# A change to a kernel

A Trainium2 kernel in raw Bass. Each change is traced through the code before it is run; then its result is given, and at the end why.

## The inputs

From the reference program:

~~~python
kernel_name = 'mk_gnn_preln_d2_gnn_r16_3212a0'
~~~

The reference program's inputs, by name, type and shape:

~~~text
x: float32 [6250, 16]
src: int32 [206250]
dst: int32 [206250]
edge_attr_16: float32 [206250, 16]
edge_type_230: int32 [206250]
L0_gnn_rel_weight: float32 [230, 16, 16]
L0_gnn_loop_weight: float32 [16, 16]
L0_gnn_rel_emb: float32 [230, 16]
L1_gnn_W_msg: float32 [16, 256]
L1_gnn_b_msg: float32 [256]
L1_gnn_W_attn: float32 [16, 256]
L1_gnn_b_attn: float32 [256]
~~~

## The kernel

This version passes the check below. Parts that the changes do not touch are left out, as marked.

~~~python
from contextlib import ExitStack
import concourse.bass as bass
from concourse import mybir
F32 = mybir.dt.float32
BF16 = mybir.dt.bfloat16
I32 = mybir.dt.int32
I16 = mybir.dt.int16
U32 = mybir.dt.uint32
ALU = mybir.AluOpType
ACT = mybir.ActivationFunctionType
AX = mybir.AxisListType
ds = bass.ds
N, D, E, R = 6250, 16, 206250, 230
PN = 125
C = N // PN
GP = 128
GC = -(-N // GP)
LASTP = N - (GC - 1) * GP
IO = D * D
BLK = 6
NBW = 8
S = BLK * NBW
# ... lines 23 to 28 stand in the diff
WCH = 512
NW = 9 * WCH
KE = 6 * D + 4
HI, MID, LO = 0, 3 * D, 5 * D
RING = 3
RO = R * D
PIECE = RO // 8
ROW = 110
NROW = E // ROW
# ... lines 38 to 46 stand in the diff
EPS = 1e-6
MIN_NORM = 1e-10
BALL = 1e-5
LN_EPS = 1e-5
def build(nc, x, src, dst, efeat, etype, relw, loopw, relemb, wmsg, bmsg, wattn, battn, out, scratch):
    table_d, srcp_d, pairp_d, _, h2_d, first_d, info_d = scratch
    ef6_d = nc.dram_tensor("ef6", ((E + S) * KE,), BF16, kind="Internal").ap()
    ctx = ExitStack()
    with ctx:
        def sb(name, shape, dt=F32):
            return ctx.enter_context(nc.sbuf_tensor(name, shape, dt))
        def sem(name):
            return ctx.enter_context(nc.semaphore(name))
# ... lines 60 to 63 left out
        score = arena[0:GP, :].rearrange("p (q s c) -> p q s c", q=2, c=IO)
# ... lines 65 to 80 left out
        efc = at(0, 2 * CHR * D).rearrange("p (q r d) -> p q r d", q=2, d=D)
# ... lines 82 to 88 left out
        prod = stage[0:GP, 0:RING * BLK * IO]
        o2 = RING * BLK * IO
        efrow = stage[0:GP, o2:o2 + S * KE // 2].bitcast(BF16)
        efs = efrow.rearrange("p (s k) -> p s k", k=KE)
        o2 += S * KE // 2
        efT = stage[0:KE, o2:o2 + S * GP].bitcast(BF16).rearrange("k (q s n) -> k q s n", q=2, n=GP)
        tabgn = stage[127:128, o2:o2 + NW // 2].bitcast(I16)
# ... lines 96 to 104 left out
        sq = work[0:GP, 0:S * D].rearrange("p (s d) -> p s d", d=D)
        sl = work[0:GP, S * D:S * D + 6 * S].rearrange("p (j s) -> p j s", s=S)
# ... lines 107 to 116 stand in the diff
        pair_sb = et_sb
        carry = efraw[:, 0, 0:2 * IO]
        wst = sb("wst", [KE, 2 * IO], BF16)
        info = sb("info", [GP, GC + 1, INFO])
# ... lines 121 to 123 left out
        tabs = sb("tabs", [128, NW], I16)
        ident = sb("ident", [128, 128])
        identb = sb("identb", [128, 128], BF16)
        tri = sb("tri", [PN, PN])
        ones = sb("ones", [GP, GP])
        zero = sb("zero", [1, 512], BF16)
# ... lines 130 to 135 left out
        iotaf = sb("iotaf", [GP, NV])
# ... lines 137 to 147 left out
        npair = sb("npair", [GP, 1], I32)
        nrm = sb("nrm", [GP, 8, C])
# ... lines 150 to 168 stand in the diff
        orow = sb("orow", [GP, 2, D])
        oidx = sb("oidx", [GP, 2], I32)
        ft = sb("ft", [GP, D])
# ... lines 172 to 177 stand in the diff
                 "cls_ready cls_ps pair_ready pair_out srcp_out pad_out efc_in0 efc_in1 ef6_split ef6_out0 ef6_out1 "
                 "loop_ready rhi_done rres_done rmid_done rsplit relw6_in rec_ready info_dram info_in deg_T plan_col plan_ps "
# ... lines 180 to 186 stand in the diff
        tgath, hgath = (m["tg0"], m["tg1"]), (m["hg0"], m["hg1"])
        block = ctx.enter_context(nc.Block())
        def bc(v, n):
            return v.unsqueeze(len(v.shape)).to_broadcast(list(v.shape) + [n])
        def steps(eng):
# ... lines 192 to 199 stand in the diff
        def _(sp):
            sp.dma_start(rec[:, :, 0:D], x.rearrange("(p c) d -> p c d", p=PN)).then_inc(m["x_in"], 16)
            sp.dma_start(dst_sb, dst.rearrange("(p e) -> p e", p=PN)).then_inc(m["dst_in"], 16)
            sp.wait_ge(m["wzero"], 1)
            sp.dma_start(relW[0:D, 0:RO].rearrange("i (r o) -> i r o", o=D), relw.rearrange("r i o -> i r o")).then_inc(m["relw_in"], 16)
            sp.dma_start(relW[D:D + 1, 0:RO], relemb.rearrange("(a r) o -> a (r o)", a=1)).then_inc(m["relw_in"], 16)
            sp.dma_start(relW[0:D, RO:RO + D], loopw).then_inc(m["relw_in"], 16)
            sp.dma_start(src_sb, src.rearrange("(p e) -> p e", p=PN)).then_inc(m["edges_in"], 16)
            sp.dma_start(et_sb, etype.rearrange("(p e) -> p e", p=PN)).then_inc(m["edges_in"], 16)
            for j, (wt, bias) in enumerate(((wattn, battn), (wmsg, bmsg))):
                sp.dma_start(wraw[0:D, j * IO:(j + 1) * IO], wt).then_inc(m["wraw_in"], 16)
                sp.dma_start(wraw[D:D + 1, j * IO:(j + 1) * IO], bias.rearrange("(a c) -> a c", a=1)).then_inc(m["wraw_in"], 16)
            sp.wait_ge(m["rsplit"], 1)
# ... lines 213 to 223 left out
            rows = table_d.rearrange("(p c r) d -> p c (r d)", p=PN, c=C)
            with sp.Fori(0, C // 2) as t:
                for j in range(2):
                    sp.wait_ge(m["tbl_sb"], t * 8 + (4 * j + 4 + 2))
# ... lines 228 to 230 left out
            sp.wait_ge(m["wsplit"], 1)
            for j, part in enumerate((0, 1, 2, 0, 1, 0)):
                sp.dma_start(wst[j * D:(j + 1) * D, :], wparts[0:D, part, :]).then_inc(m["wts_in"], 16)
            for part in range(3):
                sp.dma_start(wst[6 * D + part:6 * D + part + 1, :], wparts[D:D + 1, part, :]).then_inc(m["wts_in"], 16)
            sp.dma_start(wst[KE - 1:KE, :], urow[:]).then_inc(m["wts_in"], 16)
            sp.wait_ge(m["wts_in"], 16 * 10)
            sp.wait_ge(m["tbl_out0"], 2 * 16 * (C // 2))
# ... lines 239 to 256 stand in the diff
            for j in range(2):
                sp.wait_ge(m[f"ef6_out{j}"], 16 * (ECH // 2))
        @block.gpsimd
        def _(pool):
            pool.memset(ident[:], 0.0).then_inc(m["init"], 1)
# ... lines 262 to 274 left out
            for c in range(C + 1):
                pool.indirect_dma_start(out=dstblk[:, c, :], out_offset=None, in_=dst.rearrange("(r w) -> r w", w=ROW),
                                        in_offset=bass.IndirectOffsetOnAxis(ap=rowi[:, c:c + 1].bitcast(U32), axis=0)).then_inc(m["rows_in"], 16)
# ... lines 278 to 291 left out
            pairs = pool.value_load(npair[0:1, 0:1], min_val=(GC + 1) // 2, max_val=NW // 2 - 2)
# ... lines 293 to 296 left out
            cum = [pool.alloc_register("cumP0"), pool.alloc_register("cumP1")]
            for r in cum:
                pool.reg_mov(r, 0)
            def pair_block(w, q):
                pool.wait_ge(m["bst_ready"], w + 1)
                pool.sem_inc(m["passed"], 1)
                pool.indirect_dma_start(out=blkidx[:, q, :], out_offset=None, in_=pairp_d.rearrange("(e a) -> e a", a=1),
                                        in_offset=bass.IndirectOffsetOnAxis(ap=bst[:, q:q + 1].bitcast(U32), axis=0)).then_inc(m["blk_in"], 16)
            def gather(rows, idx, q, b, n, done):
                for s in range(b * n, (b + 1) * n):
                    pool.indirect_dma_start(out=gath[:, q, s, :], out_offset=None, in_=rows,
                                            in_offset=bass.IndirectOffsetOnAxis(ap=idx[:, q, s:s + 1].bitcast(U32), axis=0)).then_inc(done[q], 16)
            pair_block(0, 0)
# ... lines 310 to 383 stand in the diff
                w = pool.snap(sent)
                pool.wait_ge(m["fin"], w + 1)
                pool.sem_inc(m["passed"], 1)
                with pool.If(w > 0):
                    pool.wait_ge(m["out_done"], w * 16)
                    pool.sem_inc(m["passed"], 1)
# ... lines 390 to 441 stand in the diff
        @block.tensor
        def _(pe):
            pe.wait_ge(m["const"], 2)
            pe.wait_ge(m["htan_ready"], 1)
            for t in range((C + 7) // 8):
                if t >= 3:
                    pe.wait_ge(m["hT_sb"], t - 2)
                for j in range(min(8, C - 8 * t)):
                    last = nc.tensor.transpose(psTb[0:KT, t % 3, j, 0:PN], htan6[:, 8 * t + j, :, :].rearrange("p j k -> p (j k)"),
                                               identb[0:PN, 0:PN])
                last.then_inc(m["hT_ps"], 1)
# ... lines 453 to 476 left out
            nc.tensor.matmul(psT[0:GP, 8, 0:1], ones[0:GC, :], col[:, 2:3], start=True, stop=True).then_inc(m["plan_ps"], 1)
            pe.wait_ge(m["plan_col"], 2)
            pairs, nstep = steps(pe)
            with pe.Fori(0, nstep) as t:
                pe.wait_ge(m["win_hot"], t + 1)
                for j, rhs in ((0, winhot), (1, winhot), (2, winrel)):
                    last = nc.tensor.matmul(psT[0:GP, 4 * j:4 * j + 4, :].rearrange("p a n -> p (a n)"), lhs[:, j, :],
                                            rhs, start=True, stop=True)
                last.then_inc(m["win_ps"], 1)
            pe.wait_ge(m["win_ready"], 16)
            pe.wait_ge(m["wts_in"], 16 * 10)
# ... lines 488 to 500 stand in the diff
                    last = nc.tensor.matmul(psW[0:GP, h % 2, j * IO:(j + 1) * IO], efT[:, q, h * HALF + j, 0:GP],
                                            wst[:, c0:c0 + IO], start=True, stop=True)
                last.then_inc(m["w_ready"], 1)
            def exp_sums(q, h):
                for s in range(h * HALF, (h + 1) * HALF):
                    nc.tensor.matmul(psS[0:GP, 0:IO], ident[0:GP, 0:GP], score[:, q, s, :], start=False, stop=False)
            def prod_sums(h):
# ... lines 508 to 525 stand in the diff
                        else:
                            with pe.If(nh > h):
                                weights(0, q, h, tb * 4)
# ... lines 529 to 540 stand in the diff
                                weights(IO, q, h, tb * 4 + nb * 2)
# ... lines 542 to 547 stand in the diff
                            with pe.If(nh > 2 * b + 1):
                                prod_sums(2 * b + 1)
                            nc.tensor.matmul(psS[0:GP, IO:2 * IO], zero[:, 0:GP], zero[:, 0:IO], start=False,
                                             stop=False).then_inc(m["q_free"], 1)
                    pe.reg_add(cumb, cumb, nb)
                    pe.reg_mov(nhp, nh)
            prev = pe.snap(nhp)
# ... lines 555 to 561 stand in the diff
            nc.scalar.activation(nrm[0:PN, 1, :], nrm[0:PN, 0, :], ACT.Sqrt).then_inc(m["std_ready"], 1)
            act.wait_ge(m["var_ready"], 2)
            nc.scalar.activation(nrm[0:PN, 1, :], nrm[0:PN, 0, :], ACT.Sqrt).then_inc(m["std_ready"], 1)
            act.wait_ge(m["relw_in"], 16 * 3)
            nc.scalar.copy(rparts[:, 0, :], relW).then_inc(m["rhi_done"], 1)
            act.wait_ge(m["rres_done"], 1)
            nc.scalar.copy(rparts[:, 1, :], relW).then_inc(m["rmid_done"], 1)
            for t in range((C + 7) // 8):
                n = min(8, C - 8 * t)
                act.wait_ge(m["hT_ps"], t + 1)
                nc.scalar.copy(hT6[:, 8 * t:8 * t + n, 0:PN], psTb[0:KT, t % 3, 0:n, 0:PN]).then_inc(m["hT_sb"], 1)
# ... lines 573 to 576 left out
                        act.sem_inc(m["passed"], 1)
# ... lines 578 to 592 left out
            pairs = act.value_load(npair[0:1, 0:1], min_val=(GC + 1) // 2, max_val=NW // 2 - 2)
            with act.Fori(0, pairs) as i:
                for q in range(2):
# ... lines 596 to 599 left out
                    nc.scalar.activation(sl[:, 3, :], sl[:, 2, :], ACT.Tanh, scale=SQC).then_inc(m["th_ready"], 1)
            act.wait_ge(m["hnorm"], 1)
            nc.scalar.activation(nrm[:, 1, 0:GC], nrm[:, 0, 0:GC], ACT.Sqrt).then_inc(m["hnorm_out"], 1)
            act.wait_ge(m["hnorm"], 2)
# ... lines 604 to 650 stand in the diff
            V.memset(urow[:, 0:IO], -BIG)
            V.memset(urow[:, IO:2 * IO], 0.0)
            V.memset(pad1[:], 1.0)
            V.memset(gath[:], 0.0)
            V.memset(zero[:], 0.0)
            V.memset(ones[:], 1.0)
# ... lines 657 to 662 stand in the diff
            V.drain().then_inc(m["pads_ready"], 1)
# ... lines 664 to 666 left out
            def tt(o, a, b, op):
                V.tensor_tensor(o, a, b, op)
                V.drain()
            def ts(o, a, s1, s2, op0, op1=None):
                if op1 is None:
                    V.tensor_scalar(o, a, s1, None, op0)
                else:
                    V.tensor_scalar(o, a, s1, s2, op0, op1)
                V.drain()
# ... lines 676 to 793 left out
            def ceil_div(o, i, n):
                ts(o, i, 1.0, None, ALU.max)
                ts(o, o, (n - 1) / 2.0, 1.0 / n, ALU.add, ALU.mult)
                ts(o, o, MAGIC, None, ALU.add)
                ts(o, o, -MAGIC, None, ALU.add)
# ... lines 799 to 818 left out
            V.tensor_scalar(info[:, :, 2 * D + 3], info[:, :, 2 * D + 1], 1.0, None, ALU.min)
            ts(col[:, 5:6], nodeid[0:GC, 0:1], 1.0 / C, None, ALU.mult)
# ... lines 821 to 827 stand in the diff
            pairs, nstep = steps(dve)
            with dve.Fori(0, nstep) as t:
# ... lines 830 to 837 left out
                pg, pn, pr = (psT[0:GP, 4 * j:4 * j + 4, :].rearrange("p a n -> p (a n)") for j in range(3))
# ... lines 839 to 848 stand in the diff
            start = info[:, :, 2 * D]
            deg = info[:, :, 2 * D + 1]
            def window_start(w, q, done):
                g, _ = window(dve, w)
# ... lines 853 to 861 stand in the diff
            for r in cum:
                dve.reg_mov(r, 0)
            def split_chunk(t, j):
                dve.wait_ge(m[f"efc_in{j}"], t * 16 + 16)
# ... lines 866 to 870 left out
                V.tensor_copy(ef6[:, j, :, MID:LO].rearrange("p r (t d) -> p r t d", d=D),
                              efres.unsqueeze(2).to_broadcast([PN, CHR, 2, D]))
# ... lines 873 to 899 stand in the diff
                    dve.wait_ge(m["th_ready"], k + 1)
# ... lines 901 to 923 left out
                            dve.sem_inc(m["passed"], 1)
                        split_chunk(i, q)
            dve.wait_ge(m["blk_in"], pairs * 32 + 16)
            dve.sem_inc(m["passed"], 1)
            A, B, T = gtmp(0), gtmp(1), gtmp(2)
# ... lines 929 to 971 left out
            tt(xnew[:, 0:GC, :], X0, T, ALU.add)
# ... lines 973 to 993 stand in the diff
                row_sum(ft[:], ratio.rearrange("p (i o) -> p o i", o=D))
                g = dve.snap(gprev, min_val=0, max_val=GC)
                V.scalar_tensor_tensor(orow[:, q, :], ft[:], info[:, ds(g, 1), 2 * D + 3],
                                       xnew[:, ds(g, 1), :].rearrange("p a d -> p (a d)"), ALU.mult, ALU.add)
                V.tensor_copy(oidx[:, q:q + 1], nidx[:, ds(g, 1)])
                V.drain().then_inc(m["fin"], 1)
            def row_free():
# ... lines 1001 to 1012 stand in the diff
                    dve.reg_add(cum[q], cum[q], nh)
                    dve.wait_ge(hgath[q], dve.snap(cum[q]) * (16 * HALF))
                    def times_h(dst_ap, b, s, at0, free=1):
                        dve.wait_ge(m["w_ready"], at0 + (s + 1))
                        hb = gath[:, q, ds(b * BLK + HALF * s, HALF), :]
                        V.tensor_tensor(dst_ap.rearrange("p s (i o) -> p s i o", o=D),
                                        psW[0:GP, s, 0:HALF * IO].rearrange("p (s i o) -> p s i o", i=D, o=D),
                                        bc(hb, D), ALU.mult).then_inc(m["w_free"], free)
# ... lines 1021 to 1027 left out
                    with dve.Fori(2, nh // 2) as b:
                        scores(b)
                        V.tensor_tensor(macc, macc, score[:, q, ds(b * BLK, BLK), :], ALU.max)
# ... lines 1031 to 1044 stand in the diff
                        finish(0, k, k + 1)
                    else:
                        with dve.If(i > 1):
# ... lines 1048 to 1079 stand in the diff
    import numpy as _np
    import concourse.bacc as _bacc
# ... lines 1082 to 1089 left out
    scratch = [nc.dram_tensor(n, s, t, kind="Internal").ap() for n, s, t in (
# ... lines 1091 to 1095 left out
~~~

## The check

Each version is built for the chip and then run in the instruction-level simulator with its race detector on. The run must end, and the outputs must be finite and agree with the reference within bounds. A version can fail by a data race, a semaphore race, a deadlock, NaN or inf, wrong values, a read of memory that it has not written, or a refusal by the build. The simulator fills memory that was never written with NaN and refuses most reads of bytes that still belong to an earlier tile.

## Change 1, to the kernel above

~~~diff
--- before.py
+++ after.py
@@ -23,6 +23,8 @@
 MINB = 3
 HALF = BLK // 2
 NHW, MINH = 2 * NBW, 2 * MINB
+GSTEP = 64
+MINS = MINH * HALF
 NV = 128
 KT = 6 * (D + 1)
 TSTEP = 19
@@ -38,9 +40,8 @@
 RPP = NROW // PN
 EPP = E // PN
 INFO = 2 * D + 4
-ERP = E // PN
 ECH = 50
-CHR = ERP // ECH
+CHR = E // PN // ECH
 BIG = 2.0 ** 120
 CURV = 0.01
 SQC = 0.1
@@ -107,10 +108,7 @@
         macc = work[0:GP, 0:BLK * IO].rearrange("p (s c) -> p s c", c=IO)
         def col256(j, n=1):
             return work[0:GP, BLK * IO + j * IO:BLK * IO + (j + n) * IO]
-        mold, ratio = col256(0), col256(1)
-        total = col256(2, 2)
-        mnew, diff = col256(4), col256(5)
-        cfac = col256(8, 2).rearrange("p (q c) -> p q c", q=2)
+        mold, ratio, diff, cfac = (col256(j) for j in range(4))
         gath = sb("gath", [GP, 2, S, D])
         efraw = sb("efraw", [GP, 2, max(S * D, EPP // 2)])
         et_sb = efraw[0:PN, :, :].rearrange("p q n -> p (q n)")[:, 0:EPP].bitcast(I32)
@@ -150,19 +148,13 @@
         bstf = sb("bstf", [GP, 2])
         bst = sb("bst", [GP, 2], I32)
         rem = sb("rem", [GP, 2])
-        keep = sb("keep", [GP, 2])
-        keepbig = sb("keepbig", [GP, 2])
         blkidx = sb("blkidx", [GP, 2, S], I32)
         hidx = sb("hidx", [GP, 2, S], I32)
         valid = sb("valid", [GP, 2, S])
         wv = work[0:GP, 0:2 * WCH].rearrange("p (a n) -> p a n", a=2)
-        winst = sb("winst", [GP, 2, 2])
-        winno = sb("winno", [GP, 2])
-        evalid = sb("evalid", [GP, S], I32)
         ebst = sb("ebst", [GP, 2], I32)
-        erem = sb("erem", [GP, 2])
-        ekeep = sb("ekeep", [GP, 2])
-        ekeepbig = sb("ekeepbig", [GP, 2])
+        ebstf, eover, erem, efresh, ekeep, ekeepbig = (sb(n, [GP, 2]) for n in ("ebstf", "eover", "erem", "efresh", "ekeep", "ekeepbig"))
+        minus_e = sb("minus_e", [GP, 1])
         npad = sb("npad", [GP, 1])
         lsum = sb("lsum", [GP, 1])
         nsum = sb("nsum", [GP, D])
@@ -172,6 +164,7 @@
         psW = ctx.enter_context(nc.psum_tensor("psW", [128, 2, 1024], F32))
         psS = ctx.enter_context(nc.psum_tensor("psS", [128, 512], F32))
         psT = ctx.enter_context(nc.psum_tensor("psT", [128, 12, 128], F32))
+        mnew = psT[0:GP, 8:10, :].rearrange("p a n -> p (a n)")
         psTb = psT[:, :, :].rearrange("p a n -> p (a n)").bitcast(BF16).rearrange("p (t s n) -> p t s n", t=3, n=128)
         names = ("x_in dst_in edges_in relw_in wts_in wzero pads_ready const var_ready std_ready htan_ready hT_ps hT_sb "
                  "srcp_ready tbl_ps tbl_sb tbl_out0 tbl_out1 firsts_ready firsts_dram firstrow_in rows_ready rows_in "
@@ -180,7 +173,7 @@
                  "win_ready win_hot win_ps "
                  "passed tab_ready wraw_in wsplit win_iota loop_n loop_t "
                  "bst_ready blk_in tg0 tg1 l0_math n2_ready th_ready hnorm hnorm_out h2_ready h2_out "
-                 "keep_ready src_in ef_in valid_in mold_ready tot_done carry_done "
+                 "start_ready src_in0 src_in1 ef_in idx_ready valid_in mold_ready m0_ready "
                  "hg0 hg1 h_free efT_ps efT_sb w_ready w_free d_ready c_ready "
                  "sub_done exp_done q_ready q_free sum_done sum_read fin out_done init").split()
         m = {n: sem("s_" + n) for n in names}
@@ -192,8 +185,11 @@
             n = eng.value_load(npair[0:1, 0:1], min_val=(GC + 1) // 2, max_val=NW // 2 - 2)
             return n, (2 * n + 2) // WCH + 1
         def window(eng, k):
-            v = eng.value_load(tabgn[:, ds(k, 1)], min_val=0, max_val=GC * NHW + NHW - 1)
-            return v // NHW, v % NHW + 1
+            v = eng.value_load(tabgn[:, ds(k, 1)], min_val=0, max_val=GC * GSTEP + GSTEP - 1)
+            return v // GSTEP, (v % GSTEP) // 4 + 1
+        def window_slots(eng, k):
+            v = eng.value_load(tabgn[:, ds(k, 1)], min_val=0, max_val=GC * GSTEP + GSTEP - 1)
+            return v // GSTEP, (v % GSTEP) // 4 * HALF + v % 4 + 1
         def blocks(nh):
             return (nh + 1) // 2
         @block.sync
@@ -239,18 +235,17 @@
             sp.wait_ge(m["tbl_out1"], 2 * 16 * (C // 2))
             efrows = efeat.rearrange("(p c r) d -> p c (r d)", p=PN, c=ECH)
             ef6rows = ef6_d[0:E * KE].rearrange("(p c n) -> p c n", p=PN, c=ECH)
-            def chunk_in(c, j):
-                sp.dma_start(efc[:, j, :, :].rearrange("p r d -> p (r d)"), efrows[:, c, :]).then_inc(m[f"efc_in{j}"], 16)
-            for j in range(2):
-                chunk_in(j, j)
+            def chunk_in(rows, j):
+                sp.dma_start(efc[:, j, :, :].rearrange("p r d -> p (r d)"), rows).then_inc(m[f"efc_in{j}"], 16)
             def chunk_out(rows, j):
                 sp.dma_start(rows, ef6[:, j, :, :].rearrange("p r k -> p (r k)")).then_inc(m[f"ef6_out{j}"], 16)
+            for j in range(2):
+                chunk_in(efrows[:, j, :], j)
             with sp.Fori(0, ECH // 2 - 1) as t:
                 for j in range(2):
                     sp.wait_ge(m["ef6_split"], t * 2 + (j + 1))
                     chunk_out(ef6rows[:, ds(2 * t + j, 1), :].rearrange("p a n -> p (a n)"), j)
-                    sp.dma_start(efc[:, j, :, :].rearrange("p r d -> p (r d)"),
-                                 efrows[:, ds(2 * t + (j + 2), 1), :].rearrange("p a n -> p (a n)")).then_inc(m[f"efc_in{j}"], 16)
+                    chunk_in(efrows[:, ds(2 * t + (j + 2), 1), :].rearrange("p a n -> p (a n)"), j)
             for j in range(2):
                 sp.wait_ge(m["ef6_split"], ECH - 1 + j)
                 chunk_out(ef6rows[:, ECH - 2 + j, :], j)
@@ -310,74 +305,45 @@
             with pool.Fori(0, pairs) as i:
                 for q in range(2):
                     k = 2 * i + q
-                    _, nh = window(pool, k)
+                    _, ns = window_slots(pool, k)
                     pool.wait_ge(m["blk_in"], 16 * k + 16)
                     pool.wait_ge(m["l0_math"], k + 1)
                     pool.sem_inc(m["passed"], 1)
-                    for b in range(MINH):
-                        gather(table_d, blkidx, q, b, HALF, tgath)
+                    for b in range(MINS):
+                        gather(table_d, blkidx, q, b, 1, tgath)
                     if q:
-                        pool.wait_ge(tgath[0], pool.snap(cum[0]) * (16 * HALF))
+                        pool.wait_ge(tgath[0], pool.snap(cum[0]) * 16)
                         pool.sem_inc(m["passed"], 1)
                     else:
                         with pool.If(i > 0):
-                            pool.wait_ge(tgath[1], pool.snap(cum[1]) * (16 * HALF))
+                            pool.wait_ge(tgath[1], pool.snap(cum[1]) * 16)
                             pool.sem_inc(m["passed"], 1)
                     pair_block(k + 1, 1 - q)
-                    for b in range(MINH, NHW):
-                        with pool.If(nh > b):
-                            gather(table_d, blkidx, q, b, HALF, tgath)
-                    pool.reg_add(cum[q], cum[q], nh)
+                    with ExitStack() as deeper:
+                        for b in range(MINS, S):
+                            deeper.enter_context(pool.If(ns > b))
+                            gather(table_d, blkidx, q, b, 1, tgath)
+                    pool.reg_add(cum[q], cum[q], ns)
             pool.wait_ge(m["blk_in"], pairs * 32 + 16)
             pool.sem_inc(m["passed"], 1)
             pool.wait_ge(m["srcp_out"], 16)
             pool.wait_ge(m["ef6_out0"], 16 * (ECH // 2))
             pool.wait_ge(m["ef6_out1"], 16 * (ECH // 2))
-            G = nc.gpsimd
-            def edge_start(w, q):
-                g, _ = window(pool, w)
-                G.tensor_copy(winst[:, q, :].unsqueeze(1), info[:, ds(g, 1), 2 * D:2 * D + 2])
-                G.tensor_copy(winno[:, q:q + 1], tabs[0:GP, ds(w, 1)])
-                G.drain()
-                G.tensor_scalar(erem[:, q:q + 1], winno[:, q:q + 1], -float(S), winst[:, q, 1:2], ALU.mult, ALU.add)
-                G.tensor_scalar(winst[:, q, 0:1], winno[:, q:q + 1], float(S), winst[:, q, 0:1], ALU.mult, ALU.add)
-                G.tensor_scalar(ekeep[:, q:q + 1], winno[:, q:q + 1], 1.0, None, ALU.min)
-                G.drain()
-                G.tensor_scalar(ekeepbig[:, q:q + 1], ekeep[:, q:q + 1], -1.0, 2.0 * BIG, ALU.add, ALU.mult)
-                G.tensor_scalar(ebst[:, q:q + 1], winst[:, q, 0:1], float(E), None, ALU.min)
-                G.drain().then_inc(m["keep_ready"], 1)
             def src_block(q):
                 pool.indirect_dma_start(out=blkidx[:, q, :], out_offset=None, in_=srcp_d.rearrange("(e a) -> e a", a=1),
-                                        in_offset=bass.IndirectOffsetOnAxis(ap=ebst[:, q:q + 1].bitcast(U32), axis=0)).then_inc(m["src_in"], 16)
+                                        in_offset=bass.IndirectOffsetOnAxis(ap=ebst[:, q:q + 1].bitcast(U32), axis=0)).then_inc(m[f"src_in{q}"], 16)
             def edge_rows(q):
                 pool.indirect_dma_start(out=efrow, out_offset=None, in_=ef6_d.rearrange("(e k) -> e k", k=KE),
                                         in_offset=bass.IndirectOffsetOnAxis(ap=ebst[:, q:q + 1].bitcast(U32), axis=0)).then_inc(m["ef_in"], 16)
-            def edge_ids(w, q):
-                pool.wait_ge(m["src_in"], 16 * w + 16)
-                pool.sem_inc(m["passed"], 1)
-                G.tensor_scalar(evalid[:], iotaf[:, 0:S], erem[:, q:q + 1], None, ALU.is_lt)
-                G.drain()
-                G.tensor_tensor(hidx[:, q, :], blkidx[:, q, :], evalid[:], ALU.mult)
-                G.drain()
-            def edge_valid(w, q):
-                pool.wait_ge(m["ef_in"], 16 * w + 16)
-                pool.sem_inc(m["passed"], 1)
-                G.tensor_scalar(efs[:, :, KE - 1], iotaf[:, 0:S], erem[:, q:q + 1], None, ALU.is_ge)
-                G.drain().then_inc(m["valid_in"], 1)
-            def carry_over(w, q):
-                pool.wait_ge(m["tot_done"], w + 1)
-                pool.wait_ge(m["c_ready"], w + 1)
-                G.tensor_tensor(carry.rearrange("p (a c) -> p a c", a=2), total.rearrange("p (a c) -> p a c", a=2),
-                                cfac[:, q, :].unsqueeze(1).to_broadcast([GP, 2, IO]), ALU.mult).then_inc(m["carry_done"], 1)
-            edge_start(0, 0)
+            pool.wait_ge(m["start_ready"], 1)
             src_block(0)
             edge_rows(0)
+            pool.wait_ge(m["start_ready"], 2)
+            src_block(1)
             pool.wait_ge(m["h2_ready"], 1)
             for c in range(GC):
                 pool.indirect_dma_start(out=h2_d, out_offset=bass.IndirectOffsetOnAxis(ap=nidx1[:, c:c + 1].bitcast(U32), axis=0),
                                         in_=h2[:, c, :], in_offset=None, bounds_check=N, oob_is_err=False).then_inc(m["h2_out"], 16)
-            edge_ids(0, 0)
-            edge_valid(0, 0)
             sent = pool.alloc_register("sent")
             pool.reg_mov(sent, 0)
             def scatter(q):
@@ -390,52 +356,35 @@
                 pool.indirect_dma_start(out=out, out_offset=bass.IndirectOffsetOnAxis(ap=oidx[:, q:q + 1].bitcast(U32), axis=0),
                                         in_=orow[:, q, :], in_offset=None, bounds_check=N - 1, oob_is_err=False).then_inc(m["out_done"], 16)
                 pool.reg_add(sent, sent, 1)
-            for r in cum:
-                pool.reg_mov(r, 0)
+            def next_ids(w, q):
+                pool.wait_ge(m["start_ready"], w + 1)
+                pool.sem_inc(m["passed"], 1)
+                src_block(q)
             pool.wait_ge(m["h2_out"], 16 * GC)
             with pool.Fori(0, pairs) as i:
                 for q in range(2):
                     k = 2 * i + q
                     _, nh = window(pool, k)
+                    pool.wait_ge(m["idx_ready"], k + 1)
                     pool.wait_ge(m["h_free"], k + 1)
                     pool.sem_inc(m["passed"], 1)
                     for b in range(MINH):
                         gather(h2_d, hidx, q, b, HALF, hgath)
                         if b == 1:
-                            pool.wait_ge(m["mold_ready"], k + 1)
-                            pool.sem_inc(m["passed"], 1)
-                            edge_start(k + 1, 1 - q)
-                            src_block(1 - q)
-                        if b == 2:
                             if q:
-                                edge_valid(k, q)
+                                next_ids(k + 1, 0)
                             else:
                                 with pool.If(i > 0):
-                                    edge_valid(k, q)
+                                    next_ids(k + 1, 1)
                     for b in range(MINH, NHW):
                         with pool.If(nh > b):
                             gather(h2_d, hidx, q, b, HALF, hgath)
-                    if q:
-                        pool.wait_ge(hgath[0], pool.snap(cum[0]) * (16 * HALF))
-                        pool.sem_inc(m["passed"], 1)
-                    else:
-                        with pool.If(i > 0):
-                            pool.wait_ge(hgath[1], pool.snap(cum[1]) * (16 * HALF))
-                            pool.sem_inc(m["passed"], 1)
-                    pool.reg_add(cum[q], cum[q], nh)
-                    edge_ids(k + 1, 1 - q)
                     pool.wait_ge(m["efT_ps"], k * (S // 8) + (S // 8))
                     pool.sem_inc(m["passed"], 1)
                     edge_rows(1 - q)
-                    if q:
-                        carry_over(k - 1, 0)
-                    else:
-                        with pool.If(i > 0):
-                            carry_over(k - 1, 1)
                     with pool.If(i > 0):
                         scatter(q)
-            edge_valid(2 * pairs, 0)
-            carry_over(2 * pairs - 1, 1)
+            next_ids(2 * pairs + 1, 1)
             for q in range(2):
                 scatter(q)
             pool.wait_ge(m["out_done"], pairs * 32)
@@ -488,13 +437,11 @@
             cumb, nhp = pe.alloc_register("cumBp"), pe.alloc_register("nhPrev")
             pe.reg_mov(cumb, 0)
             pe.reg_mov(nhp, 0)
-            def transposes(w):
-                pe.wait_ge(m["valid_in"], w + 1)
-                for t in range(S // 8):
-                    pe.wait_ge(m["efT_sb"], w * (S // 8) + (t + 1))
-                    for j in range(8):
-                        last = nc.tensor.transpose(psTb[0:KE, t % 3, j, 0:GP], efs[:, 8 * t + j, :], identb[0:GP, 0:GP])
-                    last.then_inc(m["efT_ps"], 1)
+            def transposes(w, t):
+                pe.wait_ge(m["efT_sb"], w * (S // 8) + (t + 1))
+                for j in range(8):
+                    last = nc.tensor.transpose(psTb[0:KE, t % 2, j, 0:GP], efs[:, 8 * t + j, :], identb[0:GP, 0:GP])
+                last.then_inc(m["efT_ps"], 1)
             def weights(c0, q, h, at0):
                 pe.wait_ge(m["w_free"], at0 + (h + 1))
                 for j in range(HALF):
@@ -508,18 +455,18 @@
                 for s in range(HALF):
                     c0 = (h % (2 * RING) * HALF + s) * IO
                     nc.tensor.matmul(psS[0:GP, IO:2 * IO], ident[0:GP, 0:GP], prod[:, c0:c0 + IO], start=False, stop=False)
-            def close_sums(w):
-                pe.wait_ge(m["carry_done"], w + 1)
-                nc.tensor.matmul(psS[0:GP, :], ident[0:GP, 0:GP], carry, start=False, stop=False)
+            def close_sums():
                 nc.tensor.matmul(psS[0:GP, :], zero[:, 0:GP], zero[:], start=False, stop=True).then_inc(m["sum_done"], 1)
-            transposes(0)
+            pe.wait_ge(m["valid_in"], 1)
+            for t in range(S // 8):
+                transposes(0, t)
             with pe.Fori(0, pairs) as i:
                 for q in range(2):
                     k = 2 * i + q
                     _, nh = window(pe, k)
                     nb = blocks(nh)
                     tb, prev = pe.snap(cumb), pe.snap(nhp)
-                    pe.wait_ge(m["efT_sb"], k * (S // 8) + (S // 8 + 3))
+                    pe.wait_ge(m["efT_sb"], k * (S // 8) + (S // 8 + 2))
                     for h in range(NHW):
                         if h < MINH:
                             weights(0, q, h, tb * 4)
@@ -529,12 +476,14 @@
                         with pe.If(prev > h):
                             exp_sums(1 - q, h)
                     with pe.If(prev > 0):
-                        close_sums(k - 1)
+                        close_sums()
                     for h in range(2):
                         weights(IO, q, h, tb * 4 + nb * 2)
-                    transposes(k + 1)
-                    pe.wait_ge(m["tot_done"], k + 1)
-                    nc.tensor.matmul(psS[0:GP, :], zero[:, 0:GP], zero[:], start=True, stop=False)
+                    pe.wait_ge(m["valid_in"], k + 2)
+                    for t in range(2):
+                        transposes(k + 1, t)
+                    pe.wait_ge(m["sum_read"], k + 1)
+                    nc.tensor.matmul(psS[0:GP, :], ident[0:GP, 0:GP], carry, start=True, stop=False)
                     for b in range(NBW):
                         for h in range(2 * b + 2, min(2 * b + 4, NHW)):
                             if h < MINH:
@@ -542,6 +491,8 @@
                             else:
                                 with pe.If(nh > h):
                                     weights(IO, q, h, tb * 4 + nb * 2)
+                        if b + 2 < S // 8:
+                            transposes(k + 1, b + 2)
                         with pe.If(nb > b):
                             pe.wait_ge(m["q_ready"], tb + (b + 1))
                             prod_sums(2 * b)
@@ -555,7 +506,7 @@
             for h in range(NHW):
                 with pe.If(prev > h):
                     exp_sums(1, h)
-            close_sums(2 * pairs - 1)
+            close_sums()
         @block.scalar
         def _(act):
             act.wait_ge(m["var_ready"], 1)
@@ -604,47 +555,62 @@
             nc.scalar.activation(nrm[:, 1, 0:GC], nrm[:, 0, 0:GC], ACT.Sqrt).then_inc(m["hnorm_out"], 1)
             act.wait_ge(m["hnorm"], 3)
             nc.scalar.activation(nrm[:, 1, 0:GC], nrm[:, 0, 0:GC], ACT.Sqrt).then_inc(m["hnorm_out"], 1)
+            def edge_start(w, q):
+                g, _ = window(act, w)
+                n = tabs[0:GP, ds(w, 1)]
+                one = ones[0:GP, 0:1]
+                A = nc.scalar
+                A.activation(ebstf[:, q:q + 1], n, ACT.Identity, bias=info[:, ds(g, 1), 2 * D], scale=float(S))
+                A.activation(erem[:, q:q + 1], n, ACT.Identity, bias=info[:, ds(g, 1), 2 * D + 1], scale=-float(S))
+                A.activation(efresh[:, q:q + 1], n, ACT.Relu, bias=one, scale=-1.0)
+                A.drain()
+                A.activation(eover[:, q:q + 1], ebstf[:, q:q + 1], ACT.Relu, bias=minus_e[:], scale=1.0)
+                A.activation(ekeep[:, q:q + 1], efresh[:, q:q + 1], ACT.Identity, bias=one, scale=-1.0)
+                A.mul(ekeepbig[:, q:q + 1], efresh[:, q:q + 1], -2.0 * BIG)
+                A.drain()
+                A.activation(ebst[:, q:q + 1], eover[:, q:q + 1], ACT.Identity, bias=ebstf[:, q:q + 1], scale=-1.0)
+                A.drain().then_inc(m["start_ready"], 1)
+            def copy_T(w, q, t):
+                act.wait_ge(m["efT_ps"], w * (S // 8) + (t + 1))
+                nc.scalar.copy(efT[:, q, 8 * t:8 * t + 8, 0:GP], psTb[0:KE, t % 2, :, 0:GP]).then_inc(m["efT_sb"], 1)
+            def exps(v):
+                nc.scalar.activation(v, v, ACT.Exp).then_inc(m["exp_done"], 1)
+            for w in range(2):
+                edge_start(w, w)
             cumb = act.alloc_register("cumBa")
             act.reg_mov(cumb, 0)
-            def copies(w, q):
-                for t in range(S // 8):
-                    act.wait_ge(m["efT_ps"], w * (S // 8) + (t + 1))
-                    nc.scalar.copy(efT[:, q, 8 * t:8 * t + 8, 0:GP], psTb[0:KE, t % 3, :, 0:GP]).then_inc(m["efT_sb"], 1)
-            act.wait_ge(m["d_ready"], 1)
-            copies(0, 0)
+            for t in range(S // 8):
+                copy_T(0, 0, t)
+            act.wait_ge(m["m0_ready"], 1)
             with act.Fori(0, pairs) as i:
                 for q in range(2):
                     k = 2 * i + q
-                    act.wait_ge(m["keep_ready"], k + 1)
                     nc.scalar.activation(mold, mnew, ACT.Identity, bias=ekeepbig[:, q:q + 1],
                                          scale=ekeep[:, q:q + 1]).then_inc(m["mold_ready"], 1)
+                    nc.scalar.drain()
+                    edge_start(k + 2, q)
                     _, nh = window(act, k)
-                    nb = blocks(nh)
                     tb = act.snap(cumb)
-                    act.wait_ge(m["d_ready"], k + 2)
-                    nc.scalar.activation(cfac[:, q, :], diff, ACT.Exp).then_inc(m["c_ready"], 1)
-                    if q:
-                        act.wait_ge(m["sum_read"], k + 1)
-                        nc.scalar.copy(total, psS[0:GP, :]).then_inc(m["tot_done"], 1)
-                    else:
-                        with act.If(i > 0):
-                            act.wait_ge(m["sum_read"], k + 1)
-                            nc.scalar.copy(total, psS[0:GP, :]).then_inc(m["tot_done"], 1)
-                    copies(k + 1, 1 - q)
-                    with act.Fori(0, nh // 2) as b:
-                        act.wait_ge(m["sub_done"], tb + b + 1)
-                        v = score[:, q, ds(b * BLK, BLK), :]
-                        nc.scalar.activation(v, v, ACT.Exp).then_inc(m["exp_done"], 1)
+                    act.wait_ge(m["d_ready"], k + 1)
+                    nc.scalar.activation(cfac, diff, ACT.Exp).then_inc(m["c_ready"], 1)
+                    for b in range(NBW):
+                        if b < MINB:
+                            act.wait_ge(m["sub_done"], tb + (b + 1))
+                            exps(score[:, q, b * BLK:(b + 1) * BLK, :])
+                        else:
+                            with act.If(nh > 2 * b + 1):
+                                act.wait_ge(m["sub_done"], tb + (b + 1))
+                                exps(score[:, q, b * BLK:(b + 1) * BLK, :])
+                        if b < S // 8:
+                            copy_T(k + 1, 1 - q, b)
                     with act.If(nh % 2 > 0):
-                        act.wait_ge(m["sub_done"], tb + nb)
-                        v = score[:, q, ds((nh - 1) // 2 * BLK, HALF), :]
-                        nc.scalar.activation(v, v, ACT.Exp).then_inc(m["exp_done"], 1)
-                    act.reg_add(cumb, cumb, nb)
+                        act.wait_ge(m["sub_done"], tb + blocks(nh))
+                        exps(score[:, q, ds((nh - 1) // 2 * BLK, HALF), :])
+                    act.reg_add(cumb, cumb, blocks(nh))
         @block.vector
         def _(dve):
             V = nc.vector
-            for name, n in (("tbl_sb", 2), ("l0_math", 2), ("h_free", 2), ("efT_sb", 3), ("w_free", 2), ("q_free", RING),
-                            ("sum_read", 1), ("tot_done", 1), ("mold_ready", 1)):
+            for name, n in (("tbl_sb", 2), ("l0_math", 2), ("h_free", 2), ("efT_sb", 2), ("w_free", 2), ("q_free", RING)):
                 dve.sem_inc(m[name], n)
             V.memset(relW[:, RO:RO + D], 0.0)
             V.drain().then_inc(m["wzero"], 1)
@@ -657,6 +623,7 @@
             V.memset(info[:], 0.0)
             V.memset(npad[:], float(N))
             V.memset(lamsum[:], 0.0)
+            V.memset(minus_e[:], -float(E))
             V.memset(xnew[:], 0.0)
             V.memset(htan6[:, :, 0:3, D:D + 1], 1.0)
             V.memset(htan6[:, :, 3:6, D:D + 1], 0.0)
@@ -821,7 +788,7 @@
             ts(col[:, 5:6], col[:, 5:6], MAGIC, None, ALU.add)
             ts(col[:, 5:6], col[:, 5:6], -MAGIC, None, ALU.add)
             ts(col[:, 5:6], col[:, 5:6], -float(GC), None, ALU.add)
-            for j, cc in ((0, 5), (1, 1)):
+            for j, cc in ((0, 5), (1, 0)):
                 ts(lhs[:, j, :], ones[0:GC, :], col[:, cc:cc + 1], None, ALU.mult)
             V.tensor_copy(lhs[:, 2, :], ones[0:GC, :])
             V.drain().then_inc(m["plan_col"], 1)
@@ -839,10 +806,12 @@
                 V.tensor_copy(tabs[0:GP, ds(WCH * t, WCH)], pr)
                 V.tensor_copy(wv[:, 0, :], pr)
                 V.drain()
-                V.scalar_tensor_tensor(wv[:, 0, :], wv[:, 0, :], -float(NHW), pn, ALU.mult, ALU.add)
-                V.tensor_scalar(wv[:, 1, :], pg, float(NHW), float(NHW * GC - 1), ALU.mult, ALU.add)
-                V.drain()
-                ts(wv[:, 0, :], wv[:, 0, :], float(NHW), float(MINH), ALU.min, ALU.max)
+                V.scalar_tensor_tensor(wv[:, 0, :], wv[:, 0, :], -float(S), pn, ALU.mult, ALU.add)
+                V.tensor_scalar(wv[:, 1, :], pg, float(GSTEP), float(GSTEP * GC - 2), ALU.mult, ALU.add)
+                V.drain()
+                ts(wv[:, 0, :], wv[:, 0, :], float(S), float(MINS), ALU.min, ALU.max)
+                tt(wv[:, 1, :], wv[:, 1, :], wv[:, 0, :], ALU.add)
+                ceil_div(wv[:, 0, :], wv[:, 0, :], HALF)
                 tt(tabtmp[:, ds(WCH * t, WCH)], wv[0:1, 1, :], wv[0:1, 0, :], ALU.add)
             V.drain().then_inc(m["tab_ready"], 1)
             dve.wait_ge(m["win_ready"], 16)
@@ -853,9 +822,7 @@
                 n = tabs[0:GP, ds(w, 1)]
                 V.scalar_tensor_tensor(bstf[:, q:q + 1], n, float(S), start[:, ds(g, 1)], ALU.mult, ALU.add)
                 V.scalar_tensor_tensor(rem[:, q:q + 1], n, -float(S), deg[:, ds(g, 1)], ALU.mult, ALU.add)
-                V.tensor_scalar(keep[:, q:q + 1], n, 1.0, None, ALU.min)
-                V.drain()
-                V.tensor_scalar(keepbig[:, q:q + 1], keep[:, q:q + 1], -1.0, 2.0 * BIG, ALU.add, ALU.mult)
+                V.drain()
                 V.tensor_scalar(bst[:, q:q + 1], bstf[:, q:q + 1], float(E), None, ALU.min)
                 V.drain().then_inc(done, 1)
             cum = [dve.alloc_register("cumV0"), dve.alloc_register("cumV1")]
@@ -873,27 +840,24 @@
                 V.drain()
                 V.tensor_tensor(ef6[:, j, :, LO:LO + D], efres, ef6[:, j, :, MID:MID + D], ALU.subtract)
                 V.drain().then_inc(m["ef6_split"], 1)
+            window_start(0, 0, m["bst_ready"])
+            window_start(1, 1, m["bst_ready"])
             dve.wait_ge(m["tbl_out0"], 2 * 16 * (C // 2))
             dve.wait_ge(m["tbl_out1"], 2 * 16 * (C // 2))
             V.memset(ef6[:, :, :, 6 * D:6 * D + 3], 1.0)
             V.memset(ef6[:, :, :, KE - 1:KE], 0.0)
-            window_start(0, 0, m["bst_ready"])
             with dve.Fori(0, pairs) as i:
                 for q in range(2):
                     k = 2 * i + q
                     G = gath[:, q, :, :]
-                    g, nh = window(dve, k)
-                    dve.reg_add(cum[q], cum[q], nh)
+                    g, ns = window_slots(dve, k)
+                    dve.reg_add(cum[q], cum[q], ns)
                     V.tensor_scalar(valid[:, q, :], iotaf[:, 0:S], rem[:, q:q + 1], None, ALU.is_lt)
-                    if q:
-                        dve.wait_ge(m["blk_in"], 16 * k)
-                        dve.sem_inc(m["passed"], 1)
-                    else:
-                        with dve.If(i > 0):
-                            dve.wait_ge(m["blk_in"], 16 * k)
-                            dve.sem_inc(m["passed"], 1)
-                    window_start(k + 1, 1 - q, m["bst_ready"])
-                    dve.wait_ge(tgath[q], dve.snap(cum[q]) * (16 * HALF))
+                    V.drain()
+                    dve.wait_ge(m["blk_in"], 16 * k + 16)
+                    dve.sem_inc(m["passed"], 1)
+                    window_start(k + 2, q, m["bst_ready"])
+                    dve.wait_ge(tgath[q], dve.snap(cum[q]) * 16)
                     tt(sq, G, G, ALU.mult)
                     row_sum(sl[:, 0, :], sq)
                     V.tensor_scalar(sl[:, 1, :], sl[:, 0, :], MIN_NORM, None, ALU.max).then_inc(m["n2_ready"], 1)
@@ -973,21 +937,35 @@
             norm_relu(h2, xnew[:, 0:GC, :], gtmp(3), nrm[:, :, 0:GC], m["hnorm"], m["hnorm_out"], 3)
             V.drain().then_inc(m["h2_ready"], 1)
             V.memset(mnew, 0.0)
-            V.memset(total, 0.0)
-            V.drain().then_inc(m["d_ready"], 1)
+            V.memset(carry, 0.0)
+            V.drain().then_inc(m["m0_ready"], 1)
+            dve.sem_inc(m["sum_read"], 1)
             sent = dve.alloc_register("sentV")
             dve.reg_mov(sent, 0)
             cumb, cumh = dve.alloc_register("cumBv"), dve.alloc_register("cumHv")
             code, gprev = dve.alloc_register("codeV"), dve.alloc_register("gPrevV")
             for r in cum + [cumb, cumh, gprev]:
                 dve.reg_mov(r, 0)
+            def edge_ids(t, q):
+                dve.wait_ge(m[f"src_in{q}"], t * 16 + 16)
+                dve.sem_inc(m["passed"], 1)
+                V.scalar_tensor_tensor(hidx[:, q, :], iotaf[:, 0:S], erem[:, q:q + 1], blkidx[:, q, :], ALU.is_lt, ALU.mult)
+                V.drain().then_inc(m["idx_ready"], 1)
+            def edge_valid(w, q):
+                dve.wait_ge(m["ef_in"], 16 * w + 16)
+                dve.sem_inc(m["passed"], 1)
+                V.tensor_scalar(efs[:, :, KE - 1], iotaf[:, 0:S], erem[:, q:q + 1], None, ALU.is_ge)
+                V.drain().then_inc(m["valid_in"], 1)
             def next_code(k):
-                dve.reg_mov(code, dve.value_load(tabgn[:, ds(k, 1)], min_val=0, max_val=GC * NHW + NHW - 1))
-            def finish(q, n, k):
+                dve.reg_mov(code, dve.value_load(tabgn[:, ds(k, 1)], min_val=0, max_val=GC * GSTEP + GSTEP - 1))
+            def finish(q, n, k=None):
                 dve.wait_ge(m["sum_done"], n)
                 V.reciprocal(ratio, psS[0:GP, 0:IO])
                 if k is not None:
                     next_code(k)
+                    dve.wait_ge(m["c_ready"], n + 1)
+                    V.tensor_tensor(carry.rearrange("p (a c) -> p a c", a=2), psS[0:GP, :].rearrange("p (a c) -> p a c", a=2),
+                                    cfac.unsqueeze(1).to_broadcast([GP, 2, IO]), ALU.mult)
                 V.drain()
                 V.tensor_tensor(ratio, ratio, psS[0:GP, IO:2 * IO], ALU.mult)
                 V.drain().then_inc(m["sum_read"], 1)
@@ -1001,12 +979,15 @@
                 dve.reg_add(sent, sent, 16)
                 dve.wait_ge(m["out_done"], dve.snap(sent))
                 dve.sem_inc(m["passed"], 1)
+            edge_ids(0, 0)
+            edge_valid(0, 0)
+            edge_ids(0, 1)
             next_code(0)
             with dve.Fori(0, pairs) as i:
                 for q in range(2):
                     k = 2 * i + q
-                    v = dve.snap(code, min_val=0, max_val=GC * NHW + NHW - 1)
-                    g, nh = v // NHW, v % NHW + 1
+                    v = dve.snap(code, min_val=0, max_val=GC * GSTEP + GSTEP - 1)
+                    g, nh = v // GSTEP, dve.snap((v % GSTEP) // 4 + 1, min_val=1, max_val=NHW)
                     nb = blocks(nh)
                     last, odd = (nh - 1) // 2, nh % 2
                     tb, th = dve.snap(cumb), dve.snap(cumh)
@@ -1031,14 +1012,31 @@
                     with dve.If(odd > 0):
                         scores(last, 1)
                         V.tensor_tensor(macc[:, 0:HALF, :], macc[:, 0:HALF, :], score[:, q, ds(last * BLK, HALF), :], ALU.max)
-                    V.drain()
+                    edge_valid(k + 1, 1 - q)
                     tt(macc[:, 0:HALF, :], macc[:, 0:HALF, :], macc[:, HALF:BLK, :], ALU.max)
-                    dve.wait_ge(m["mold_ready"], k + 2)
+                    dve.wait_ge(m["mold_ready"], k + 1)
                     V.tensor_tensor(macc[:, 0, :], macc[:, 0, :], macc[:, 1, :], ALU.max)
                     V.tensor_tensor(macc[:, 2, :], macc[:, 2, :], mold, ALU.max)
                     V.drain()
                     tt(mnew, macc[:, 0, :], macc[:, 2, :], ALU.max)
                     V.tensor_tensor(diff, mold, mnew, ALU.subtract).then_inc(m["d_ready"], 1)
+                    def from_max(b, n):
+                        blk = score[:, q, ds(b * BLK, n), :]
+                        V.tensor_tensor(blk, blk, mnew.unsqueeze(1).to_broadcast([GP, n, IO]),
+                                        ALU.subtract).then_inc(m["sub_done"], 1)
+                    def messages(b, halves=2):
+                        n = halves * HALF
+                        dve.wait_ge(m["q_free"], tb + b + 1)
+                        par = (b % RING) * (BLK * IO)
+                        for s in range(halves):
+                            times_h(prod[:, ds(par + HALF * s * IO, HALF * IO)].rearrange("p (s c) -> p s c", c=IO), b, s,
+                                    th * 2 + nh + b * 2, 3 - halves)
+                        V.drain()
+                        dve.wait_ge(m["exp_done"], tb + b + 1)
+                        pr = prod[:, ds(par, n * IO)]
+                        V.tensor_tensor(pr, pr, score[:, q, ds(b * BLK, n), :].rearrange("p s c -> p (s c)"),
+                                        ALU.mult).then_inc(m["q_ready"], 1)
+                    from_max(0, BLK)
                     if q:
                         with dve.If(i > 0):
                             row_free()
@@ -1048,32 +1046,22 @@
                             row_free()
                         with dve.If(i > 0):
                             finish(1, k, k + 1)
-                        with dve.Else():
+                        with dve.If(i < 1):
                             next_code(1)
-                    def messages(b, halves=2):
-                        n = halves * HALF
-                        blk = score[:, q, ds(b * BLK, n), :]
-                        V.tensor_tensor(blk, blk, mnew.unsqueeze(1).to_broadcast([GP, n, IO]),
-                                        ALU.subtract).then_inc(m["sub_done"], 1)
-                        dve.wait_ge(m["q_free"], tb + b + 1)
-                        par = (b % RING) * (BLK * IO)
-                        for s in range(halves):
-                            times_h(prod[:, ds(par + HALF * s * IO, HALF * IO)].rearrange("p (s c) -> p s c", c=IO), b, s,
-                                    th * 2 + nh + b * 2, 3 - halves)
-                        V.drain()
-                        dve.wait_ge(m["exp_done"], tb + b + 1)
-                        pr = prod[:, ds(par, n * IO)]
-                        V.tensor_tensor(pr, pr, blk.rearrange("p s c -> p (s c)"), ALU.mult).then_inc(m["q_ready"], 1)
-                    with dve.Fori(0, nh // 2) as b:
+                    edge_ids(i + 1, q)
+                    messages(0)
+                    with dve.Fori(1, nh // 2) as b:
+                        from_max(b, BLK)
                         messages(b)
                     with dve.If(odd > 0):
+                        from_max(last, HALF)
                         messages(last, 1)
                     V.drain().then_inc(m["h_free"], 1)
                     dve.reg_add(cumb, cumb, nb)
                     dve.reg_add(cumh, cumh, nh)
                     dve.reg_mov(gprev, g)
             row_free()
-            finish(1, pairs * 2, None)
+            finish(1, pairs * 2)
 _INS = ["x", "src", "dst", "edge_attr_16", "edge_type_230", "L0_gnn_rel_weight", "L0_gnn_loop_weight", "L0_gnn_rel_emb",
         "L1_gnn_W_msg", "L1_gnn_b_msg", "L1_gnn_W_attn", "L1_gnn_b_attn"]
 def kernel(**inputs):
~~~

### Trace

1. Hunks, in order.
 - Constants: `GSTEP=64`, `MINS=18`, and `CHR` respelled.
 - `work` columns: `mold, ratio, diff, cfac`; `total` goes, `mnew` moves.
 - SBUF: edge tiles and `minus_e`.
 - PSUM: `mnew = psT[0:GP, 8:10, :]`.
 - Semaphores: `start_ready`, `src_in0/1`, `idx_ready`, `m0_ready` in; `keep_ready`, `src_in`, `tot_done`, `carry_done` out.
 - `window` decodes base 64; `window_slots` is new.
 - SP: `chunk_in` refactored.
 - Pool: per-slot layer-0 gathers under nested Ifs; edge arithmetic and the carry leave Pool.
 - PE: transposes use `t % 2` and are interleaved; `carry` opens psS.
 - ACT: `edge_start`, interleaved `copy_T` and `exps`.
 - DVE: table encoding, `window_start` two ahead and earlier, `edge_ids`, `edge_valid`, carry in `finish`, `from_max` split from `messages`.

2. Encoding. `pg` carries g−GC, since col 5 has `-float(GC)` added, so `float(GSTEP * GC - 2)` under `ALU.add` gives 64g−2. Adding ns and nh gives a code c = ns+nh−2. For ns=18, nh=6: c=22, decoded nh=22//4+1=6 and ns=15+2+1=18. For ns=19, nh=7: c=24, decoded 7 and 19. For ns=48, nh=16: c=62, decoded 16 and 48. `ceil_div` by 3 at 18, 19, 21 rounds 6.33, 6.67, 7.33 to 6, 7, 7. The largest code, below 3200, fits I16. `lhs` now takes col 0 instead of col 1; the lines filling them are left out, though the new unit, slots, fits a degree column.

3. Is `mnew` safe in PSUM? psW takes 8 KiB, psS 2 KiB and psT 6 KiB: eight banks. Each psTb `t` is 8·128 bf16 = 2 KiB, so `t % 2` uses psT's first two banks, and slots 8:10 lie in the third. The Trainium skill's PSUM page says two engines on one bank and quadrant collide, reads included. ACT reads `mnew` for `mold` at k+1 only after all `sub_done` of window k, so every `from_max` read has finished. DVE next writes it after `mold_ready >= k+2`. Both `diff` and `from_max` have one PSUM input, which is legal. Closed.

4. Transposes against copies. `efT_sb` starts at 2. Window 0: t=0 and t=1 need 1 and 2; t=2 needs the first copy, of the same bank. For window k+1, t=0 needs 6(k+1)+1, hence the preceding window's copies through t=4, the last on that bank. PE's weights wait for 6k+8, all six copies. Closed.

5. Can PE, ACT and DVE cycle? In trip b PE issues `transposes(k + 1, b + 2)`, which needs `copy_T` b, which follows `exps(b)`, which needs `from_max(b)`. That follows `messages(b-1)`, whose `q_ready` PE passed in trip b−1. `exps(1)` follows `copy_T` 0, whose transpose precedes the carry matmul. With nh=7, PE trip 3 waits for copy 3; ACT skips full block 3 and copies it, then serves the odd exp after copy 5. With nh=6 the transposes are outside `If(nb > b)`, so t=5 still arrives. `weights` h=2 waits for `w_free` from `messages(0)`, whose own weights were issued earlier. No cycle.

6. Pool against DVE. At k DVE waits in `edge_ids(i + 1, q)` for window k+2. Pool issues that block in trip k+1: `idx_ready >= k+2` is met by 2 initial plus k, and `h_free >= k+2` by 2 plus k completed trips. `start_ready >= k+3` comes from ACT's `edge_start(k + 2)`. Pool's scatter at k needs `fin` k−1, given by `finish` in DVE trip k−1. At the last trip, window 2p+1 comes from `next_ids(2 * pairs + 1, 1)` after Pool's loop. At k=0 the skipped call is covered by initial `src_block(1)`. Closed.

7. Reuse of `ebst`, `erem`, `ekeep`. ACT overwrites side q with window k+2 in trip k, after `mold` and a drain. `edge_valid(k, q)` read `erem` and waited for the `ebst` DMA in DVE trip k−1, before the `sub_done` ACT consumed. Source ids were consumed at k−2. `edge_rows(1-q)` uses `ebst` already covered by `start_ready`. Removed Pool waits on `hgath` guarded `hidx`; DVE now writes `hidx[q]` after its own full `hgath[q]` wait. Reuse of `hgath[q]` is ordered by `h_free`.

8. Do the ACT formulas match? min(start,E) is s − relu(s−E). For no=0, `efresh`=1, `ekeep`=0, `ekeepbig`=−2·BIG; for no≥1 they give 0, 1, 0. RAW pairs are separated by `A.drain()`. `minus_e` is memset and drained before `hnorm`. ACT reads I16 tabs and writes I32 ids; the ScalarE page states no prohibition of these dtypes, but also no integer example, so some build risk remains.

9. Carry. `finish` at k waits `sum_done >= k` and `c_ready >= k+1`, multiplies psS by `cfac`, and increments `sum_read` after drains. PE waits for k+1, counting the initial 1, then opens the whole bank with `start=True`. At k=0 `carry` is zero; PE also waited on `valid_in`, posted by drains after the memset. `cfac` is rewritten only after the next `d_ready`, later than `finish`. Closed.

10. DVE hazards. The removed drain before the macc fold is replaced by the drain ending `edge_valid`. `mnew` is drained inside `tt` before `diff` and `from_max`; `messages` drains before its product.

11. Layer 0. `window_start(k + 2, q)` overwrites `bst[q]` after `blk_in >= 16k+16` and `rem[q]` after the drain following `valid`. Gather totals advance by ns on both engines, and the reg_add is outside the ExitStack. Ungathered slots stay finite from `V.memset(gath[:], 0.0)`.

12. `window_start(0, 0...)` now precedes DVE's `tbl_out0/1` waits. Formerly `bst_ready` carried those waits to Pool's first `gather(table_d, ...)`. Does Pool wait on the table itself? Its lines just before `cum`, and others earlier, are left out. The printed Pool lines show no such wait, so a DRAM race remains possible but unproven. The ef6 memsets themselves remain behind both waits.

13. Weighing: all printed protocol counts close. The open risks are the earlier `bst_ready` in step 12 (race if Pool lacks a table wait), then ACT's integer operands in step 8. The riskiest new access fully shown is `mnew` in PSUM, closed by the last `sub_done` and `mold_ready`. The forecast is a pass.

Verdict before the run: it passes the check (chance of passing: 66 in 100).

### Result

The version passed the check. It also gave the right result on a Trainium2 chip.

## Why change 1 passed

A near version failed with a semaphore race:

~~~text
SemaphoreRace: DVE (I-5115) waits for semaphore $168 s_src_in >= 16, which can be met by Pool (I-1176) (incremented it to 16) and also by Pool (I-1183) (incremented it to 32): on hardware the wait may pass after either.
~~~

From that version to this one:

~~~diff
--- before.py
+++ after.py
@@ -174,5 +174,5 @@
                  "passed tab_ready wraw_in wsplit win_iota loop_n loop_t "
                  "bst_ready blk_in tg0 tg1 l0_math n2_ready th_ready hnorm hnorm_out h2_ready h2_out "
-                 "start_ready src_in ef_in idx_ready valid_in mold_ready m0_ready "
+                 "start_ready src_in0 src_in1 ef_in idx_ready valid_in mold_ready m0_ready "
                  "hg0 hg1 h_free efT_ps efT_sb w_ready w_free d_ready c_ready "
                  "sub_done exp_done q_ready q_free sum_done sum_read fin out_done init").split()
@@ -332,5 +332,5 @@
             def src_block(q):
                 pool.indirect_dma_start(out=blkidx[:, q, :], out_offset=None, in_=srcp_d.rearrange("(e a) -> e a", a=1),
-                                        in_offset=bass.IndirectOffsetOnAxis(ap=ebst[:, q:q + 1].bitcast(U32), axis=0)).then_inc(m["src_in"], 16)
+                                        in_offset=bass.IndirectOffsetOnAxis(ap=ebst[:, q:q + 1].bitcast(U32), axis=0)).then_inc(m[f"src_in{q}"], 16)
             def edge_rows(q):
                 pool.indirect_dma_start(out=efrow, out_offset=None, in_=ef6_d.rearrange("(e k) -> e k", k=KE),
@@ -947,6 +947,6 @@
             for r in cum + [cumb, cumh, gprev]:
                 dve.reg_mov(r, 0)
-            def edge_ids(w, q):
-                dve.wait_ge(m["src_in"], 16 * w + 16)
+            def edge_ids(t, q):
+                dve.wait_ge(m[f"src_in{q}"], t * 16 + 16)
                 dve.sem_inc(m["passed"], 1)
                 V.scalar_tensor_tensor(hidx[:, q, :], iotaf[:, 0:S], erem[:, q:q + 1], blkidx[:, q, :], ALU.is_lt, ALU.mult)
@@ -982,5 +982,5 @@
             edge_ids(0, 0)
             edge_valid(0, 0)
-            edge_ids(1, 1)
+            edge_ids(0, 1)
             next_code(0)
             with dve.Fori(0, pairs) as i:
@@ -1049,5 +1049,5 @@
                         with dve.If(i < 1):
                             next_code(1)
-                    edge_ids(k + 2, q)
+                    edge_ids(i + 1, q)
                     messages(0)
                     with dve.Fori(1, nh // 2) as b:
~~~

The near version broke at the source-id prefetch. Pool now issues `src_block(0)` and, after `start_ready`, `src_block(1)` with nothing between them that waits for the first to land, so two gathers can be in flight together. In the near version both added 16 to one `s_src_in`, and `edge_ids(0, 0)` waited for 16. The message says that wait could be met by Pool (I-1176), which took the count to 16 in the simulator, or by Pool (I-1183), which took it to 32.

The rule is the Trainium skill's DMA page: the 16 engines finish independently, so two in-flight DMAs on one semaphore can fill the count before the first has fully landed, and its remedy is one semaphore per in-flight slot. DVE could then build `hidx` from a partly stale `blkidx`.

The passing line is `.then_inc(m[f"src_in{q}"], 16)`, paired with `dve.wait_ge(m[f"src_in{q}"], t * 16 + 16)`. Side q carries windows q, q+2, ..., so t is 0 in the prologue and `i + 1` in the loop. The next gather on that side is issued only after `pool.wait_ge(m["idx_ready"], k + 1)`, which DVE posts after its earlier wait on that side, so at most one increment per semaphore is outstanding. The kernel before the change waited on `src_in` in `edge_ids` before issuing the next `src_block`.

The trace in hindsight. The forecast was right, but the trace did not isolate the deciding point: step 6 checks that the source-id chain makes progress and never asks whether two gathers share a completion count; step 1 only lists `src_in0/1`. Recounted: step 2's codes 22, 24 and 62 decode as stated, and step 6's last call, window 2p+1 with t = pairs, matches the final trip's `edge_ids(i + 1, q)` at i = pairs−1.

Steps 2 and 12 rested on left-out lines, and step 8 left the dtype question open. The result settles all three for the checker: the build accepted ACT's integer operands, no DRAM race was reported, and the values agreed. The chip run also gave the right result.

To carry over. When a change lets a second DMA be issued before the first one's wait, check that each in-flight slot has its own semaphore and that the wait value counts only that slot's transfers, or that every increment a wait does not count is ordered after the wait or after the increments it counts.
